# Differential attention block with sorted top-one routing over eight experts

A Trainium2 kernel in raw Bass, and a series of changes to it. Each change is traced through the code, then its result is given.

For eight batches the kernel projects rotated queries and keys, splits them into bf16 parts stored in DRAM, and computes masked differential attention over `PHASES` pipelined steps. The attention output is normalised, projected, layer-normed into `x1_all`, and routed to one of eight experts; `sort` on Pool scatters each token row to its expert's region of `x_sorted`. Slots of up to 256 sorted rows then pass through the expert network, a second layer norm (`mix`, `spread`, `normalise`) and a scatter to `out`. PE, ScalarE, VectorE, Pool and SP each run their own instruction stream, and hand-placed counting semaphores order every hand-over. During the phases PSUM is shared through a ring of three banks freed by `s_nfree`, a ring of four freed by `s_sfree`, and one bank, `pv_b`.

## The inputs

The reference program's inputs, by name, type and shape:

~~~text
L0_attn_x: float32 [8, 512, 128]
L0_attn_Wq: float32 [128, 128]
L0_attn_Wk: float32 [128, 64]
L0_attn_Wv: float32 [128, 64]
L0_attn_Wo: float32 [128, 128]
L0_attn_lambda_q1: float32 [4]
L0_attn_lambda_k1: float32 [4]
L0_attn_lambda_q2: float32 [4]
L0_attn_lambda_k2: float32 [4]
L0_attn_rms_w: float32 [8]
L0_ffn_router_w: float32 [128, 8]
L0_ffn_router_b: float32 [8]
L0_ffn_w1: float32 [8, 128, 1024]
L0_ffn_w2: float32 [8, 512, 128]
~~~

## The kernel

This version passes the check below. Parts that the changes do not touch are left out, as marked.

~~~python
import math
from contextlib import ExitStack
import numpy as np
import concourse.bass as bass
from concourse import mybir
F32 = mybir.dt.float32
BF16 = mybir.dt.bfloat16
U32 = mybir.dt.uint32
I32 = mybir.dt.int32
ALU = mybir.AluOpType
ACT = mybir.ActivationFunctionType
AX = mybir.AxisListType
B, T, E = 8, 512, 128
P = 128
H, KVH = 16, 8
HD = E // H // 2
NI = T // P
NX = 8
FFN = 512
NF = FFN // P
LAMBDA_INIT = 0.8 - 0.6 * math.exp(-0.3 * 12)
RMS_EPS, LN_EPS = 1e-6, 1e-5
MASKED = -1e30
BIG = 3e38
MINUS_ONES = float(np.uint32(0xBF80BF80).view(np.float32))
Q_PART = [0, 0, 0, 1, 1, 2]
K_PART = [0, 1, 2, 0, 1, 0]
TERMS = len(Q_PART)
L = 64
NB = T // L
KROWS = TERMS * HD
MAXROWS = 3
VW = 2 * HD + 1
SUPER = KVH // 2
NS = B * SUPER
CH = [0, 8, 1, 7, 2, 6, 3, 5, 4]
NC = len(CH)
NU = 2 * NC
LAG = 2
PHASES = NS + LAG
STEPS = [(0, 1), (2, 3), (3, 2), (4, 5), (5, 4), (6, 7), (7, 6), (8, 8)]
PIECES = [(0, 0, 256), (0, 256, T), (2, 448, T), (1, 64, 288), (1, 288, T), (4, 384, T), (3, 128, T), (5, 192, T),
          (6, 320, T), (7, 256, T)]
PV_AT = {3: [0], 5: [1, 2], 6: [3], 7: [4, 5], 8: [6]}
PV_TAIL_AT = {0: [7], 1: [8, 9]}
NPV = len(PIECES)
NEWTON = 15
SLOT = 256
NSLOT = B * T // SLOT + NX - 1
NTILE = B * T // P
PAD = T + SLOT
REGION = B * T + PAD
GROUP_BATCH = [B - 3, B - 2, B - 1]
FULL = [-((NX * (SLOT - 1) - T * (b + 1)) // SLOT) for b in GROUP_BATCH[:2]]
COUNT = [FULL[0], FULL[1] - FULL[0], NSLOT - FULL[1]]
FIRST = [0, FULL[0], FULL[1]]
BLOCKS = B * T // P + NX - 1 - 2 * FULL[1]
SHORT = 2 * COUNT[2] - BLOCKS
PAIRS = COUNT[2] - SHORT
ORDER = list(range(COUNT[2]))
COLUMN = list(range(FIRST[2])) + [FIRST[2] + i for i in ORDER]
WIDE = [2] * FIRST[2] + [2 if i < PAIRS else 1 for i in ORDER]
def before(j, steps):
    return sum(steps(i) for i in range(j))
def ln_before(j):
    return before(j, lambda i: 2 + 3 * WIDE[i])
def norm_before(j):
    return before(j, lambda i: WIDE[i])
def roots_before(j):
    return before(j, lambda i: 1 + WIDE[i])
def outs_before(j, par):
    return before(j, lambda i: 16 * WIDE[i] if i % 2 == par else 0)
SORTED_ROWS = NX * REGION + PAD
RING = 4
XW = E + 2
PAIR_USES = [(2, "turn_max", 1), (4, "turn_ot", 3)]
BATCH_USES = [(6, "q", -4), (8, "q2", -4), (2, "k", -3), (6, "k2", -3), (2, "v", -2)]
FOR_DVE = ("wo", "router", "rank")
CHAIN = {"turn_attn": (8, 8), "wo": (9, 8), "norm": (10, 3), "turn_x1": (10, 8), "router": (11, 2),
         "chances": (11, 6), "rank": (12, 2), "sort": (12, 6)}
CHAIN_SHORT = {"turn_attn": (8, 2), "wo": (8, 4), "norm": (8, 5), "turn_x1": (9, 1), "router": (9, 3),
               "chances": (9, 4), "rank": (9, 6), "sort": (9, 7)}
CHAIN_USES = ["turn_attn", "wo", "turn_x1", "router", "rank"]
TAIL = [("turn_ot", NS - 1)] + [(name, B - 1) for name in CHAIN_USES]
TAIL_NO = {use: n for n, use in enumerate(TAIL)}
JOBS = {"weigh": (6, 10, 3), "guess": (7, 4, 5), "stats": (9, 17, 6), "choose": (11, 9, 8), "chance": (12, 0, 2),
        "place": (12, 8, 3)}
JOBS_SHORT = {"stats": (8, 9), "choose": (9, 7), "chance": (9, 12), "place": (9, 13)}
def jobs_at(g, u):
    for b in range(B - 1):
        for name, (lag, first, steps) in JOBS.items():
            if b == B - 2 and name in JOBS_SHORT:
                lag, first = JOBS_SHORT[name]
                if (SUPER * b + lag, first) == (g, u):
                    for k in range(steps):
                        yield name, b, k
            else:
                k = (g - SUPER * b - lag) * NU + u - first
                if 0 <= k < steps:
                    yield name, b, k
def chain_at(name, g, t):
    for b in range(B - 1):
        lag, slot = (CHAIN_SHORT if b == B - 2 else CHAIN)[name]
        if (SUPER * b + lag, slot) == (g, t):
            return b
    return None
def uses(g, t):
    found = []
    for slot, name, lag in PAIR_USES:
        if slot == t and 0 <= g - lag < NS and (name, g - lag) not in TAIL_NO:
            found.append((name, g - lag))
    for slot, name, lag in BATCH_USES:
        b = (g - lag) // SUPER
        if slot == t and (g - lag) % SUPER == 0 and 1 <= b < B:
            found.append((name, b))
    for name in CHAIN_USES:
# ... lines 117 to 145 left out
NAT_NO, ST_NO, NAT_OUT, ST_OUT = rings()
NAT_RING, ST_RING = 3, 4
def build(nc, xT, x, wq, wv, wo, lam, rms, router_w, router_b, w12, c_rope, c_sign, c_ident, c_mask, c_tri, c_iota,
          c_rows, c_pad, out):
    with ExitStack() as ctx:
        def sb(name, shape, dt=F32):
            return ctx.enter_context(nc.sbuf_tensor(name, shape, dt))
        def bank(name, width=512):
            return ctx.enter_context(nc.psum_tensor(name, [P, width], F32))
        def sem(name):
            return ctx.enter_context(nc.semaphore(name))
        qk_parts = nc.dram_tensor("qk_parts", (B, 2, 2, SUPER * 2, TERMS, HD // 2, 4, T), BF16).ap()
        max_rows = nc.dram_tensor("max_rows", (NS, 2, 3, 2, 2, NB, L), BF16).ap()
        x_sorted = nc.dram_tensor("x_sorted", (SORTED_ROWS, XW), F32).ap()
# ... lines 160 to 217 left out
        BT = [P, NI, NX]
# ... lines 219 to 231 left out
        NG = max(COUNT)
# ... lines 233 to 252 left out
        NL = COUNT[2]
# ... lines 254 to 261 left out
        drow2 = sb("drow2", [P, 2, NX])
        base2 = sb("base2", [P, 2, NL])
        valid = sb("valid", [P, COUNT[2], SLOT // P], U32)
        es_i = sb("es_i", [P, NSLOT], I32)
        base_i = sb("base_i", [P, NSLOT], I32)
        pad_f = sb("pad_f", [P, NX])
        pad_i = sb("pad_i", [P, NX], I32)
        row_u = sb("row_u", [P, NSLOT, SLOT // P], U32)
        XS = RING * SLOT // P * XW
        wbuf = sb("wbuf", [P, RING, 3 * FFN])
        xr_flat = xr[:, :, :].rearrange("p i t -> p (i t)")
        xs = xr_flat[:, 0:XS].rearrange("p (n a d) -> p n a d", n=RING, a=SLOT // P)
        xst = xr_flat[:, XS:XS + 2 * SLOT].rearrange("p (n t) -> p n t", n=2)
        sa = sb("sa", [P, NF, SLOT])
        u_s = sb("u_s", [P, 2, NF, SLOT])
        ymix, ynorm = (sb(name, [P, 2, SLOT // P, E]) for name in ("ymix", "ynorm"))
        bst2 = sb("bst2", [P, SLOT // P, 6])
        bag2 = sb("bag2", [P, 2, SLOT // P, 2])
        var2 = sb("var2", [P, 2, SLOT // P])
        rstd2 = sb("rstd2", [P, 2, SLOT // P])
        shift2 = sb("shift2", [P, 2, SLOT // P])
        banks = [bank(f"bank{i}") for i in range(8)]
        nat_b, st_b, pv_b = banks[0:3], banks[3:7], banks[7]
        s_wq = sem("s_wq")
        s_wv = sem("s_wv")
        s_bits = sem("s_bits")
        s_sign = sem("s_sign")
        s_rope = sem("s_rope")
        s_const = sem("s_const")
        s_kminus = sem("s_kminus")
        s_xt = sem("s_xt")
        s_xn = sem("s_xn")
        s_half = sem("s_half")
        s_mzero = sem("s_mzero")
        s_vzero = sem("s_vzero")
        s_lam = sem("s_lam")
        s_lexp = sem("s_lexp")
        s_won = sem("s_won")
        s_first = sem("s_first")
        s_xr = sem("s_xr")
        s_split = [sem("s_split_q"), sem("s_split_k")]
        s_written = [sem("s_written_q"), sem("s_written_k")]
        s_vaug = sem("s_vaug")
        s_qd = [sem(f"s_qd{i}") for i in range(SUPER)]
# ... lines 306 to 324 left out
        s_tfree = sem("s_tfree")
        s_zero = sem("s_zero")
        s_rt = sem("s_rt")
        s_rexp = sem("s_rexp")
# ... lines 329 to 351 left out
        RT_STEPS = 12
        def wait(eng, s, n):
            if not isinstance(n, int) or n > 0:
                eng.wait_ge(s, n)
        def nat_wait(eng, no):
            if no >= NAT_RING:
                eng.wait_ge(s_nfree, NAT_OUT[no - NAT_RING])
        def st_wait(eng, no):
            if no >= ST_RING:
                eng.wait_ge(s_sfree, ST_OUT[no - ST_RING])
        def place(name, n):
            if (name, n) in TAIL_NO:
                return pv_b, s_tail, TAIL_NO[name, n], s_tfree
            if name in FOR_DVE:
                return nat_b[NAT_NO[name, n] % NAT_RING], s_nat, NAT_NO[name, n], s_nfree
            return st_b[ST_NO[name, n] % ST_RING], s_st, ST_NO[name, n], s_sfree
        def emptied(eng, name, n):
            if (name, n) in TAIL_NO:
                eng.wait_ge(s_tfree, TAIL_NO[name, n] + 1)
            elif name in FOR_DVE:
                eng.wait_ge(s_nfree, NAT_OUT[NAT_NO[name, n]])
            else:
                eng.wait_ge(s_sfree, ST_OUT[ST_NO[name, n]])
        def batch_of(g, lag):
            b = (g - lag) // SUPER
            return b if (g - lag) % SUPER == 0 and 0 <= b < B else None
        def over(a, shape, axis):
            return a.unsqueeze(axis).to_broadcast(shape)
        io_floor, io_ceil, io_j, io_row = (iota[:, 16 * i:16 * i + 16] for i in range(4))
        io_code, io_region = (iota[:, 64 + NX * i:64 + NX * i + NX] for i in range(2))
        io_upto = iota[:, 80:80 + NX * NX].rearrange("p (e f) -> p e f", e=NX)
        io_two, io_index = (iota[:, 144 + 32 * i:176 + 32 * i].rearrange("p (a k) -> p a k", a=2) for i in range(2))
        io_off = iota[:, 208:224]
        io_lane, io_p = iota[:, 224:224 + SLOT // P], iota[:, 226:227]
        io_token = iota[:, 227:227 + NTILE]
        consts = [(ident[:, :], c_ident), (wo_s[:, :], wo),
                  (lam_s[:, :, :].rearrange("p a d -> p (a d)"), lam.partition_broadcast(P)), (rms_s[:, :], rms),
                  (rw_s[:, :], router_w), (rb_s[:, :], router_b.partition_broadcast(P)),
                  (tri[:, :, :], c_tri), (iota[:, :], c_iota),
                  (row_u[:, :, :].rearrange("p j a -> p (j a)"), c_rows)]
        ALL_CONST = 16 * len(consts)
        TERMS_OF = [sorted(enumerate(parts_of), key=lambda of: of[1]) for parts_of in (Q_PART, K_PART)]
        PART_DONE = [1, 3, 4]
        HALF = [slice(0, T // 2), slice(T // 2, T)]
        def write_parts(eng, bn, a):
            for term, part in TERMS_OF[a]:
                wait(eng, s_split[a], 4 * bn + PART_DONE[part])
                eng.dma_start(qk_parts[bn, a, :, :, term].rearrange("f x d w t -> (f x) (d w) t"),
                              parts[:, a, part, :]).then_inc(s_written[a], 16)
        def group_of(s, r):
            return L * (s % SUPER // 2) + L // 2 * r
        def load_rows(eng, dst, s, a, done):
            for r in range(2):
                lo = group_of(s, r)
                eng.dma_start(dst[lo:lo + KROWS, s % 2].rearrange("p v j t -> p (v j t)"),
                              qk_parts[s // SUPER, a, :, 2 * (s % SUPER) + r].rearrange("f m d w t -> (m d) f (w t)"))\
                    .then_inc(done, 16)
        STORED = 16 * TERMS
        LOADED = 16 * 2
        MAXED = 16 * 2
        @block.sync
        def _(sp):
            def max_out(s):
                wait(sp, s_sfree, ST_OUT[ST_NO["turn_max", s]])
                for j in range(2):
                    sp.dma_start(max_rows[s, :, :, :, j].rearrange("r k v q l -> (r k v) q l"),
                                 mturn[:, L * j:L * j + L]).then_inc(s_mw, 16)
            def max_in(s):
                wait(sp, s_mw, 32 * (s + 1))
                for r in range(2):
                    lo = group_of(s, r) + KROWS
                    sp.dma_start(qd[lo:lo + MAXROWS, s % 2].rearrange("p v j t -> p (v j t)"),
                                 max_rows[s, r].rearrange("k v j q l -> k (v j q l)")).then_inc(s_mrow[s % SUPER], 16)
            sp.dma_start(xt_s[:, :], xT[:, 0]).then_inc(s_xt, 16)
            def operands(s):
                b, q = s // SUPER, s % SUPER
                if s >= SUPER:
                    wait(sp, s_st, ST_NO["exp", s - SUPER, NU - 1] + 1)
                for a, dst, done in ((1, kd, s_kd), (0, qd, s_qd)):
                    wait(sp, s_written[a], STORED * (b + 1))
                    load_rows(sp, dst, s, a, done[q])
            sp.wait_ge(s_xr, 4)
            sp.dma_start(bits[:, :, :], c_mask).then_inc(s_bits, 16)
            write_parts(sp, 0, 0)
# ... lines 436 to 459 left out
            def weights(j):
                if j in FIRST:
                    sp.wait_ge(s_es, FIRST.index(j) + 1)
                wait(sp, s_y, j - RING + 1)
                c = COLUMN[j]
                row = sp.value_load(es_i[0:1, c:c + 1], min_val=0, max_val=(NX - 1) * P)
                sp.dma_start(wbuf[:, j % RING, :], w12[bass.ds(row, P), :]).then_inc(s_wg[j % RING], 16)
# ... lines 467 to 469 left out
            for j in range(NSLOT):
# ... lines 471 to 478 left out
                if j in FIRST:
# ... lines 480 to 482 left out
                    wait(sp, s_base, i + 1)
                    wait(sp, s_scat[i], 16 * NI * (1 if i else GROUP_BATCH[0] + 1))
                if j >= RING:
                    wait(sp, s_ln, ln_before(j - RING) + 1 + WIDE[j - RING])
# ... lines 487 to 493 left out
        def _(pe):
            def nat_bank(s, u):
                return nat_b[NAT_NO["max", s, u] % NAT_RING]
            def st_bank(s, u):
                return st_b[ST_NO["exp", s, u] % ST_RING]
            def mask(bk, lo, h, wide, table, first, step, cols, start):
                for c in range(2):
                    pe.matmul(bk[L * c:L * c + L, :].rearrange("p (n t) -> p n t", t=L)[:, first:first + step * (wide - 1) + 1:step, cols],
                              unit_h[lo:lo + L // 2, h, :], table[lo:lo + L // 2, h, 0:wide, cols],
                              start=start, stop=True, skip_group_check=not start)
            def nat_mask(s, u):
                i = CH[u // 2]
                bk, lo = nat_bank(s, u), group_of(s, u % 2)
                first, step, wide = (NB - 1 - i, i, 2) if 0 < i < NB else (NB - 1, 1, 1)
                mask(bk, lo, 0, wide, mask_h, first, step, slice(0, L), True)
                mask(bk, lo, 1, wide, mask_h, first, step, slice(L // 2, L), False)
            def nat_part(s, u, second):
                i = CH[u // 2]
                bk, lo, wa = nat_bank(s, u), group_of(s, u % 2), L * (NB - i)
                n, cols, keys = (i - 1, slice(wa, T), T - wa) if second else (NB - 1 - i, slice(0, wa), wa)
                for c in range(2):
                    m = pe.matmul(bk[L * c:L * c + L, cols], qd[lo:lo + KROWS, s % 2, second, c, L * n:L * n + L],
                                  kd[lo:lo + KROWS, s % 2, second, c, 0:keys],
                                  start=False, stop=True, skip_group_check=True)
                return m
            def st_mask(s, u):
                i = CH[u // 2]
                bk, lo = st_bank(s, u), group_of(s, 1 - u % 2)
                step, wide = (NB - i, 2) if 0 < i < NB else (NB, 1)
                mask(bk, lo, 1, wide, turned_h, 0, step, slice(0, L), True)
                mask(bk, lo, 0, wide, turned_h, 0, step, slice(0, L // 2), False)
            def st_part(s, u, second):
                i = CH[u // 2]
                bk, lo, wa = st_bank(s, u), group_of(s, 1 - u % 2), L * (NB - i)
                n, cols, queries = (NB - i, slice(wa, T), slice(wa, T)) if second else (i, slice(0, wa), slice(L * i, T))
                for c in range(2):
                    m = pe.matmul(bk[L * c:L * c + L, cols],
                                  kd[lo:lo + KROWS + MAXROWS, s % 2, second, c, L * n:L * n + L],
                                  qd[lo:lo + KROWS + MAXROWS, s % 2, second, c, queries],
                                  start=False, stop=True, skip_group_check=True)
                return m
            def scores(g, u):
# ... lines 536 to 543 left out
                if has_st:
# ... lines 545 to 548 left out
                    st_mask(s, u)
                order = [0] if i == 0 else [1] if i == NB else [0, 1] if 2 * i > NB else [1, 0]
                for second in order:
                    if has_nat:
# ... lines 553 to 559 left out
            def pv(s, piece):
# ... lines 561 to 563 left out
                wait(pe, s_sfree, ST_OUT[ST_NO["exp", s, 2 * max(of) + 1]])
                if piece == 0:
                    wait(pe, s_ot, s)
                    if s % SUPER == 0 and s:
                        wait(pe, s_sfree, ST_OUT[ST_NO["v", s // SUPER]])
                for v in range(2):
                    pos = of[v]
                    kb = CH[pos] if v == 0 else NB - CH[pos]
                    for r in range(2):
                        t = 2 * v + r
                        back = L * kb if v == 0 else 0
                        m = pe.matmul(pv_b[32 * t:32 * t + 32, lo:hi], v_aug[:, vb, kv + v, kb, :],
                                      prob[:, pos, r, lo - back:hi - back],
                                      start=piece == 0, stop=True, skip_group_check=True)
                m.then_inc(s_pv, 1)
            def project(a, bk, cols):
                for c in range(4):
                    lo, f = 32 * c, c // 2
                    pe.matmul(bk[lo:lo + 32, cols], wq_s[:, 2 * a, lo:lo + 32], xr[:, 2 * f, cols], start=True, stop=False)
                for c in range(4):
                    lo, f = 32 * c, c // 2
                    m = pe.matmul(bk[lo:lo + 32, cols], wq_s[:, 2 * a + 1, lo:lo + 32], xr[:, 2 * f + 1, cols], start=False,
                                  stop=True)
                return m
            def project_v(bk):
                for i in range(NI):
                    m = pe.matmul(bk[:, L * i:L * i + L], xt_s[:, i * P:(i + 1) * P], wv_s[:, :], start=True, stop=True)
                return m
            def use(name, n):
                bk, done, no, _ = place(name, n)
                if (name, n) in TAIL_NO:
                    wait(pe, s_tfree, no)
                elif name in FOR_DVE:
                    nat_wait(pe, no)
                else:
                    st_wait(pe, no)
                if name == "turn_max":
# ... lines 601 to 619 left out
                elif name == "turn_x1":
                    wait(pe, s_x1, 4 * n + 4)
                    for i in range(NI):
                        m = pe.transpose(bk[:, i * P:(i + 1) * P], x1_all[:, NI * n + i, 0:E], ident[:, :])
                elif name == "router":
                    emptied(pe, "turn_x1", n)
# ... lines 626 to 644 left out
                else:
                    wait(pe, s_xr, 4 * (n + 1))
                    m = project("qk".index(name[0]), bk, HALF[len(name) - 1])
                m.then_inc(done, 1)
            pe.wait_ge(s_wq, 16)
            pe.wait_ge(s_sign, 2 + 16)
            pe.wait_ge(s_xr, 4)
            for a in range(2):
                project(a, banks[a], slice(0, T)).then_inc(s_first, 1)
            pe.wait_ge(s_wv, 16)
            project_v(banks[4]).then_inc(s_first, 1)
            pe.wait_ge(s_bits, 16)
            pe.wait_ge(s_vaug, 4)
            for a in range(2):
                pe.wait_ge(s_split[a], 2)
            for g in range(PHASES):
                for t in range(NC):
# ... lines 662 to 671 left out
            def turn_x(j):
                k, n = j // RING, j % RING
                if j == 0:
                    wait(pe, s_sfree, ST_OUT[-1])
                wait(pe, s_xs[n], 16 * (k + 1))
                wait(pe, s_xst, j)
                for a in range(WIDE[j]):
                    m = pe.transpose(banks[4][:, a * P:(a + 1) * P], xs[:, n, a, 0:E], ident[:, :])
                m.then_inc(s_xturn, 1)
# ... lines 681 to 741 left out
        def _(act):
            nc.scalar.dma_start(wq_s[:, :, :], wq).then_inc(s_wq, 16)
            nc.scalar.dma_start(sign[:, :, :], c_sign).then_inc(s_sign, 16)
            nc.scalar.dma_start(rope[:, :, :], c_rope).then_inc(s_rope, 16)
            nc.scalar.dma_start(wv_s[:, :], wv).then_inc(s_wv, 16)
            def exp(s, u):
                pos, r = u // 2, 1 - u % 2
                no = ST_NO["exp", s, u]
                wait(act, s_st, no + 1)
                if s:
                    piece = max(n for n in range(NPV) if pos in STEPS[PIECES[n][0]])
                    wait(act, s_pv, NPV * (s - 1) + piece + 1)
                nc.scalar.activation(prob[:, pos, r, :], st_b[no % ST_RING][:, :], ACT.Exp,
                                     scale=HD ** -0.5).then_inc(s_sfree, 1)
            def take_v(src, bn, done):
                for j in range(2):
                    for h in range(2):
                        nc.scalar.activation(v_aug[L * j:L * j + L, bn % 2, :, h:NB:2, VW * j:VW * j + 2 * HD],
                                             src[L * h:L * h + L, 0:NI * L]
                                             .rearrange("p (i k v) -> p k i v", k=KVH, v=2 * HD),
                                             ACT.Copy).then_inc(done, 1)
            def take(name, n):
                if name in FOR_DVE:
                    return
                bk, done, no, free = place(name, n)
                wait(act, done, no + 1)
                if name == "v":
                    wait(act, s_pv, NPV * SUPER * (n - 1))
# ... lines 770 to 784 left out
                elif name[0] in "qk":
                    a, cols = "qk".index(name[0]), HALF[len(name) - 1]
                    wait(act, s_split[a], 4 * n)
                    dst, src = rot[:, a, cols], bk[:, cols]
                else:
# ... lines 790 to 793 left out
            def chances(b):
                wait(act, s_rt, RT_STEPS * b + 2)
                wait(act, s_rt, RT_STEPS * (b - 1) + 9)
                nc.scalar.activation(chance[:, :, :].rearrange("p i e -> p (i e)"),
                                     less[:, :, :].rearrange("p i e -> p (i e)"), ACT.Exp).then_inc(s_rexp, 1)
            def take_ot(s):
                wait(act, s_pv, NPV * (s + 1))
                nc.scalar.activation(ot[:, :], pv_b[:, :], ACT.Copy).then_inc(s_ot, 1)
            def part(a, k):
                if k == 0:
                    wait(act, s_first, a + 1)
                wait(act, s_split[a], 2 * k)
                nc.scalar.activation(parts[:, a, k, :], (banks[a][:, :], rest[:, a, :])[k], ACT.Copy)\
                    .then_inc(s_split[a], 1)
            part(0, 0)
            part(0, 1)
            part(1, 0)
            for term, of in TERMS_OF[1]:
                if term == 1:
                    part(1, 1)
                wait(act, s_split[1], PART_DONE[of])
                act.dma_start(qk_parts[0, 1, :, :, term].rearrange("f x d w t -> (f x) (d w) t"), parts[:, 1, of, :])\
                    .then_inc(s_written[1], 16)
            act.wait_ge(s_first, 3)
            act.wait_ge(s_vzero, 3)
# ... lines 819 to 837 left out
            def normalise(j):
                n = j % RING
                wait(act, s_rs2, roots_before(j + 1))
                wait(act, s_outs[n % 2], outs_before(j, j % 2))
                for a in range(WIDE[j]):
                    nc.scalar.activation(ynorm[:, n % 2, a, :], ymix[:, n % 2, a, :], ACT.Identity,
                                         bias=shift2[:, n % 2, a:a + 1],
                                         scale=rstd2[:, n % 2, a:a + 1]).then_inc(s_norm, 1)
            def silu(j):
                for f in range(NF):
                    if (j, f) == (3, NF - 1):
                        chances(B - 1)
                    wait(act, s_h, NF * j + f + 1)
                    wait(act, s_u, NF * (j - 1) + f + 1)
                    nc.scalar.activation(sa[:, f, 0:P * WIDE[j]], banks[f][:, 0:P * WIDE[j]], ACT.Silu).then_inc(s_silu, 1)
# ... lines 853 to 870 left out
        def _(pool):
# ... lines 872 to 875 left out
            for j in range(2):
                pool.wait_ge(s_vzero, j + 1)
                pool.memset(v_aug[L * j:L * j + L, :, :, :, VW * j + 2 * HD:VW * j + VW]
                            .rearrange("p b k n v -> p (b k n) v"), 1.0).then_inc(s_vzero, 1)
            def turn(bn, i):
                wait(pool, s_xt, 16 * (bn + 1))
                if i == 0 and bn > 1:
                    wait(pool, s_st, ST_NO["k2", bn - 1] + 1)
                nc.gpsimd.tensor_tensor(xr[:, i, :], xt_s[:, :], rope[:, i, :], ALU.mult).then_inc(s_xr, 1)
            def split(bn, a, k):
                wait(pool, s_split[a], 4 * bn + k)
                if k == 0:
                    wait(pool, s_sfree, ST_OUT[ST_NO[("q2", "k2")[a], bn]])
                if k != 1:
                    wait(pool, s_written[a], STORED * bn)
                if k == 0:
                    m = nc.gpsimd.tensor_copy(parts[:, a, 0, :], rot[:, a, :])
# ... lines 893 to 896 left out
                else:
                    m = nc.gpsimd.tensor_tensor(parts[:, a, 2, :], rest[:, a, :], parts[:, a, 1, :], ALU.subtract)
                m.then_inc(s_split[a], 1)
            def split_max(s):
                src = mt[:, s % 2, :, :, :].rearrange("p r v q -> p r (v q)")
# ... lines 902 to 913 left out
            NH = NI * KVH * 2
            def over_total(b):
                wait(pool, s_rl, 3 * b + 3)
                wait(pool, s_post, 4 * b)
                nc.gpsimd.tensor_tensor(at[:, :, :],
                                        on_s[:, :, :, :, :].rearrange("p i k r (j v) -> p (i k r j) v", v=VW)
                                        [:, :, 0:2 * HD],
                                        rl[:, :].unsqueeze(2).to_broadcast([P, 2 * NH, 2 * HD]), ALU.mult)\
                    .then_inc(s_post, 1)
            def difference(b):
                wait(pool, s_post, 4 * b + 1)
                pair = at[:, :, :].rearrange("p (n j) v -> p n j v", j=2)
                nc.gpsimd.tensor_tensor(dif[:, :, :], pair[:, :, 0, :], pair[:, :, 1, :], ALU.add).then_inc(s_post, 1)
            def square(b):
                wait(pool, s_post, 4 * b + 2)
                nc.gpsimd.tensor_tensor(sq[:, :, :], dif[:, :, :], dif[:, :, :], ALU.mult).then_inc(s_post, 1)
# ... lines 930 to 941 left out
            def rms_norm(b):
                wait(pool, s_newton, NEWTON * (b + 1))
                wait(pool, s_post, 4 * b + 3)
                if b:
                    wait(pool, s_sfree, ST_OUT[ST_NO["turn_attn", b - 1]])
                nc.gpsimd.tensor_tensor(dn[:, :, :], dif[:, :, :],
                                        rinv[:, :].unsqueeze(2).to_broadcast([P, NH, 2 * HD]), ALU.mult)\
                    .then_inc(s_post, 1)
            def layer_norm(b):
                wait(pool, s_bn, 8 * b + 8)
                wait(pool, s_rstd, 2 * b)
                wait(pool, s_x1, 4 * b)
                nc.gpsimd.tensor_scalar(vare[:, :], bag[:, :, 1], LN_EPS, None, ALU.add).then_inc(s_rstd, 1)
                wait(pool, s_rstd, 2 * b + 1)
                nc.gpsimd.tensor_tensor(rstd[:, :], vare[:, :], half[:, 0:NI], ALU.pow).then_inc(s_rstd, 1)
                wait(pool, s_rstd, 2 * b + 2)
                for i in range(NI):
                    nc.gpsimd.tensor_scalar(x1_all[:, NI * b + i, 0:E], res[:, i, :], bag[:, i, 0:1], rstd[:, i:i + 1],
                                            ALU.subtract, ALU.mult).then_inc(s_x1, 1)
            def sort(b):
                wait(pool, s_x1, NI * (b + 1))
                pool.wait_ge(s_zero, 3)
                wait(pool, s_rt, RT_STEPS * b + 10)
                wait(pool, s_pos, b + 1)
                if b == B - 1:
                    wait(pool, s_padded, 16 * NX)
                for n in range(NI * b, NI * b + NI):
                    nc.gpsimd.indirect_dma_start(out=x_sorted,
                                                 out_offset=bass.IndirectOffsetOnAxis(pos_u[:, n:n + 1], 0),
                                                 in_=x1_all[:, n, :], in_offset=None)\
                        .then_inc(s_scat[max(0, b - GROUP_BATCH[0])], 16)
            pool.wait_ge(s_vzero, 3)
            for g in range(PHASES):
                for t in range(NC):
                    if t == 0 and 0 <= g - 1 < NS:
                        split_max(g - 1)
                    for a in range(2):
                        b = batch_of(g, a - 3)
                        if b and t < 4:
                            split(b, a, t)
                    b = batch_of(g, -4)
                    if b and t < 4:
                        turn(b, t)
                    b = batch_of(g, 6)
                    if b is not None:
                        if t == 6:
                            over_total(b)
                        if t == 7:
                            difference(b)
                    b = batch_of(g, 7)
                    if b is not None and t == 1:
                        square(b)
                    if b is not None and t == 5:
                        inverse_root(b)
                    if b is not None and t == 6:
                        rms_norm(b)
                    b = chain_at("norm", g, t)
# ... lines 999 to 1003 left out
            def scatter(j):
                pool.wait_ge(s_norm, norm_before(j + 1))
                for a in range(WIDE[j]):
                    nc.gpsimd.indirect_dma_start(out=out, out_offset=bass.IndirectOffsetOnAxis(row_u[:, j, a:a + 1], 0),
                                                 in_=ynorm[:, j % 2, a, :], in_offset=None)\
                        .then_inc(s_outs[j % 2], 16)
            def spread(j):
                par, w = j % 2, WIDE[j]
                pool.wait_ge(s_ln, ln_before(j + 1))
                wait(pool, s_norm, norm_before(j - 1))
                nc.gpsimd.tensor_tensor(rstd2[:, par, 0:w], var2[:, par, 0:w], half[:, 0:w], ALU.pow).then_inc(s_rs2, 1)
                pool.wait_ge(s_rs2, roots_before(j) + 1)
                for a in range(w):
                    nc.gpsimd.tensor_scalar(shift2[:, par, a:a + 1], bag2[:, par, a, 0:1], rstd2[:, par, a:a + 1],
                                            -1.0, ALU.mult, ALU.mult).then_inc(s_rs2, 1)
# ... lines 1019 to 1037 left out
        def _(dve):
            V = nc.vector
            V.memset(cnt[:, 0, :], 0.0).then_inc(s_zero, 1)
            V.memset(last[:, NX:NX + 1], 0.0).then_inc(s_zero, 1)
            V.memset(row0[:, NX:NX + 1], float(NX * REGION)).then_inc(s_mzero, 1)
            V.memset(row02[:, :, NX:NX + 1], float(NX * REGION)).then_inc(s_mzero, 1)
            def first_rest(a, k):
                wait(dve, s_split[a], 2 * k + 1)
                src, dst = ((banks[a][:, :], rest[:, a, :]), (rest[:, a, :], parts[:, a, 2, :]))[k]
                V.tensor_tensor(dst, src, parts[:, a, k, :], ALU.subtract).then_inc(s_split[a], 1)
            dve.wait_ge(s_sign, 16)
            dve.wait_ge(s_wq, 16)
            for a in range(2):
                V.tensor_tensor(wq_s[:, 2 * a + 1, :], wq_s[:, 2 * a + 1, :], sign[:, 0, :], ALU.mult)\
                    .then_inc(s_sign, 1)
            dve.wait_ge(s_rope, 16)
            dve.wait_ge(s_xt, 16)
            for i in range(4):
                V.tensor_tensor(xr[:, i, :], xt_s[:, :], rope[:, i, :], ALU.mult).then_inc(s_xr, 1)
            V.memset(mr[:, :, :, :, :].rearrange("p a r i n -> p (a r i n)"), -BIG).then_inc(s_mzero, 1)
            for a in range(2):
                for k in range(2):
                    first_rest(a, k)
            NH = NI * KVH * 2
            def head_constants():
# ... lines 1063 to 1072 left out
                V.tensor_scalar(wo_n[:, :], wo_s[:, :], rms_c[:, 0:1], None, ALU.mult).then_inc(s_won, 1)
                V.tensor_copy(x1_all[:, :, E + 1].bitcast(U32), io_token).then_inc(s_zero, 1)
            def first_guess(b, k):
                n = NEWTON * b
# ... lines 1077 to 1104 left out
            def row_max(s, u):
                no, i = NAT_NO["max", s, u], CH[u // 2]
                if u < 2:
                    wait(dve, s_mt, 2 * (s - 1))
                wait(dve, s_nat, no + 1)
                V.tensor_reduce(mr[:, s % 2, u % 2, i, i:i + NB],
                                nat_b[no % NAT_RING][:, :].rearrange("p (n t) -> p n t", t=L), AX.X, ALU.max)\
                    .then_inc(s_nfree, 1)
            def pair_max(s):
                wait(dve, s_nfree, NAT_OUT[NAT_NO["max", s, NU - 1]])
                wait(dve, s_msp, 4 * (s - 2) + 2)
                V.tensor_reduce(mt[:, s % 2, :, 0, ::-1], mr[:, s % 2, :, 0:NB, 0:NB], AX.X, ALU.max).then_inc(s_mt, 1)
                V.tensor_reduce(mt[:, s % 2, :, 1, :], mr[:, s % 2, :, 1:NC, NB:2 * NB], AX.X, ALU.max).then_inc(s_mt, 1)
            def take(name, n):
                if name not in FOR_DVE:
                    return
                bk, done, no, free = place(name, n)
                wait(dve, done, no + 1)
                if name == "wo":
                    wait(dve, s_xn, 16 * (n + 1))
# ... lines 1125 to 1127 left out
                elif name == "router":
                    wait(dve, s_rt, RT_STEPS * n)
                    V.tensor_tensor(logit[:, :, :], bk[:, :].rearrange("p (i d) -> p i d", i=NI)[:, :, 0:NX],
                                    over(rb_s[:, :], BT, 1), ALU.add).then_inc(free, 1)
                else:
                    if n in GROUP_BATCH:
                        V.tensor_copy(total[:, n - GROUP_BATCH[0], :], bk[:, NI * NX:NI * NX + NX]).then_inc(s_total, 1)
                    V.tensor_tensor(coded[:, :, :], bk[:, 0:NI * NX].rearrange("p (i e) -> p i e", i=NI),
                                    over(io_region, BT, 1), ALU.add).then_inc(free, 1)
            def stats(b, k):
                if k < NI:
                    emptied(dve, "wo", b)
                    V.bn_stats(bst[:, k, :], res[:, k, :]).then_inc(s_bn, 1)
                else:
                    wait(dve, s_bn, 8 * b + 4)
                    if k == NI:
                        dve.nop(nofuse=True)
                    for i in (2 * (k - NI), 2 * (k - NI) + 1):
                        V.bn_aggr(bag[:, i, :], bst[:, i, :]).then_inc(s_bn, 1)
            def choose(b, k):
# ... lines 1148 to 1153 left out
                    wait(dve, s_rexp, b)
                    V.tensor_tensor(less[:, :, :], logit[:, :, :], over(rmax[:, :], BT, 2), ALU.subtract)\
                        .then_inc(s_rt, 1)
                elif k == 2:
                    V.tensor_tensor(coded[:, :, :], logit[:, :, :], over(rmax[:, :], BT, 2), ALU.is_equal)\
                        .then_inc(s_rt, 1)
                elif k == 3:
                    V.tensor_tensor(place_f[:, :, :], coded[:, :, :], over(io_code, BT, 1), ALU.mult).then_inc(s_rt, 1)
                elif k == 4:
                    V.tensor_reduce(rtop[:, :], place_f[:, :, :], AX.X, ALU.max).then_inc(s_rt, 1)
                elif k == 5:
                    V.tensor_tensor(new, place_f[:, :, :], over(rtop[:, :], BT, 2), ALU.is_equal).then_inc(s_rt, 1)
                elif k == 6:
                    V.tensor_reduce(cnt4[:, :], new.rearrange("p i e -> p e i"), AX.X, ALU.add).then_inc(s_rt, 1)
                else:
                    dve.wait_ge(s_zero, 3)
                    V.tensor_tensor(cnt[:, b + 1, :], cnt[:, b, :], cnt4[:, :], ALU.add).then_inc(s_rt, 1)
            def chance_of(b, k):
                wait(dve, s_rt, RT_STEPS * b + 8 + k)
                if k == 0:
                    wait(dve, s_rexp, b + 1)
                    V.tensor_reduce(rsum[:, :], chance[:, :, :], AX.X, ALU.add).then_inc(s_rt, 1)
                else:
                    V.reciprocal(x1_all[:, NI * b:NI * b + NI, E], rsum[:, :]).then_inc(s_rt, 1)
            def place_of(b, k):
                wait(dve, s_rt, RT_STEPS * b + 10 + k)
                if k == 0:
                    emptied(dve, "rank", b)
                    V.tensor_tensor(place_f[:, :, :], coded[:, :, :], chosen[:, b % 2, :, :], ALU.mult)\
                        .then_inc(s_rt, 1)
                elif k == 1:
                    V.tensor_reduce(pos_f[:, :], place_f[:, :, :], AX.X, ALU.add).then_inc(s_rt, 1)
                else:
                    V.tensor_copy(pos_u[:, NI * b:NI * b + NI], pos_f[:, :]).then_inc(s_pos, 1)
                    if b in GROUP_BATCH[:2]:
                        group(GROUP_BATCH.index(b))
            def job(name, b, k):
# ... lines 1191 to 1198 left out
                elif name == "chance":
                    chance_of(b, k)
                else:
                    place_of(b, k)
            group_steps = [0]
            def step(ins):
                group_steps[0] += 1
                ins.then_inc(s_group, 1)
                dve.wait_ge(s_group, group_steps[0])
# ... lines 1208 to 1331 left out
            def last_variance():
                wait(dve, s_bn, 8 * B)
                wait(dve, s_rstd, 2 * b7)
                V.tensor_scalar(vare[:, :], bag[:, :, 1], LN_EPS, None, ALU.add).then_inc(s_rstd, 1)
            def last_norm():
                wait(dve, s_rstd, 2 * B)
                for i in range(NI):
                    V.tensor_scalar(x1_all[:, NI * b7 + i, 0:E], res[:, i, :], bag[:, i, 0:1], rstd[:, i:i + 1],
                                    ALU.subtract, ALU.mult).then_inc(s_x1, 1)
            def take_x(j):
                wait(dve, s_xturn, j + 1)
                wait(dve, s_h, NF * (j - 1))
                V.tensor_copy(xst[:, j % 2, 0:P * WIDE[j]], banks[4][:, 0:P * WIDE[j]]).then_inc(s_xst, 1)
            def mix(j):
# ... lines 1346 to 1360 left out
                for a in range(w):
                    V.bn_stats(bst2[:, a, :], ymix[:, par, a, :]).then_inc(s_ln, 1)
                wait(dve, s_ln, m + 1 + 2 * w)
                dve.nop(nofuse=True)
# ... lines 1365 to 1421 left out
def kernel(L0_attn_x, L0_attn_Wq, L0_attn_Wk, L0_attn_Wv, L0_attn_Wo, L0_attn_lambda_q1, L0_attn_lambda_k1,
# ... lines 1423 to 1460 left out
    arrays = {
# ... lines 1462 to 1465 left out
        "rms": np.tile(np.asarray(L0_attn_rms_w), H)[:, None],
# ... lines 1467 to 1477 left out
    args = [nc.dram_tensor(k, v.shape, mybir.dt.from_np(v.dtype), kind="ExternalInput").ap()
            for k, v in arrays.items()]
    args.append(nc.dram_tensor("out_dram", (B * T + NSLOT * SLOT, E), F32, kind="ExternalOutput").ap())
# ... lines 1481 to 1484 left out
~~~

## The check

Each version is built for the chip and then run in the instruction-level simulator with its race detector on. The run must end, and the outputs must be finite and agree with the reference within bounds. A version can fail by a data race (a PSUM bank conflict among them), a semaphore race, a deadlock, NaN or inf, wrong values, a read of memory that it has not written, or a refusal by the build. The simulator fills memory that was never written with NaN and refuses most reads of bytes that still belong to an earlier tile.

## Change 1, to the kernel above

~~~diff
--- before.py
+++ after.py
@@ -72,7 +72,7 @@
     return before(j, lambda i: 16 * WIDE[i] if i % 2 == par else 0)
 SORTED_ROWS = NX * REGION + PAD
 RING = 4
-XW = E + 2
+XW = 3 * E // 2
 PAIR_USES = [(2, "turn_max", 1), (4, "turn_ot", 3)]
 BATCH_USES = [(6, "q", -4), (8, "q2", -4), (2, "k", -3), (6, "k2", -3), (2, "v", -2)]
 FOR_DVE = ("wo", "router", "rank")
@@ -274,7 +274,8 @@
         xst = xr_flat[:, XS:XS + 2 * SLOT].rearrange("p (n t) -> p n t", n=2)
         sa = sb("sa", [P, NF, SLOT])
         u_s = sb("u_s", [P, 2, NF, SLOT])
-        ymix, ynorm = (sb(name, [P, 2, SLOT // P, E]) for name in ("ymix", "ynorm"))
+        ymix, ynorm = (rope[:, 2 * i:2 * i + 2, :].rearrange("p n (a d) -> p n a d", a=T // E)[:, :, 0:SLOT // P, :]
+                       for i in range(2))
         bst2 = sb("bst2", [P, SLOT // P, 6])
         bag2 = sb("bag2", [P, 2, SLOT // P, 2])
         var2 = sb("var2", [P, 2, SLOT // P])
@@ -960,7 +961,7 @@
                                             ALU.subtract, ALU.mult).then_inc(s_x1, 1)
             def sort(b):
                 wait(pool, s_x1, NI * (b + 1))
-                pool.wait_ge(s_zero, 3)
+                pool.wait_ge(s_zero, 4)
                 wait(pool, s_rt, RT_STEPS * b + 10)
                 wait(pool, s_pos, b + 1)
                 if b == B - 1:
@@ -971,6 +972,8 @@
                                                  in_=x1_all[:, n, :], in_offset=None)\
                         .then_inc(s_scat[max(0, b - GROUP_BATCH[0])], 16)
             pool.wait_ge(s_vzero, 3)
+            pool.memset(x1_all[:, :, E + 2:XW], 0.0).then_inc(s_zero, 1)
+            pool.wait_ge(s_zero, 1)
             for g in range(PHASES):
                 for t in range(NC):
                     if t == 0 and 0 <= g - 1 < NS:
@@ -1166,7 +1169,7 @@
                 elif k == 6:
                     V.tensor_reduce(cnt4[:, :], new.rearrange("p i e -> p e i"), AX.X, ALU.add).then_inc(s_rt, 1)
                 else:
-                    dve.wait_ge(s_zero, 3)
+                    dve.wait_ge(s_zero, 4)
                     V.tensor_tensor(cnt[:, b + 1, :], cnt[:, b, :], cnt4[:, :], ALU.add).then_inc(s_rt, 1)
             def chance_of(b, k):
                 wait(dve, s_rt, RT_STEPS * b + 8 + k)
~~~

The change widens `XW` to `3 * E // 2`, places `ymix` and `ynorm` inside `rope`, and adds a Pool memset of the new `x1_all` columns, with `s_zero` waits of 1 after it and 4 later. Two things are to be checked: whether `pool.wait_ge(s_zero, 1)` is sound while Pool and Vector both increment `s_zero`, and whether every read of `rope` is ordered before `ymix` and `ynorm` are written.

`s_zero` takes three printed increments from Vector: the memset of `cnt[:, 0, :]`, the memset of `last[:, NX:NX + 1]`, and the `io_token` copy in `head_constants`. A fourth comes from Pool's new memset. Vector's `cnt` memset opens its stream with no wait in front; Pool's memset stands behind `pool.wait_ge(s_vzero, 3)`. No printed line orders the two. `pool.wait_ge(s_zero, 1)` can therefore be met by the `cnt` memset alone, while Pool's own memset is still unfinished. One threshold has two possible releasers on two engines, which is a semaphore race.

A chip would not be harmed here. The new columns are read by the scatter in `sort`, behind `pool.wait_ge(s_zero, 4)`, which needs all four increments.

`rope` is read 4 times by Vector and 28 times by `turn`, each read counted on `s_xr`. PE waits for 32 in `use("q", 7)`, ahead of `turn_x(0)`, which starts the slots that fill `ymix` and `ynorm`. That place holds; the build fails the check at the first.

Verdict: it fails with a semaphore race.

Result: the version failed with a semaphore race.

~~~text
SemaphoreRace: Pool (I-17141) waits for semaphore $152 s_zero >= 1, which can be met by DVE (I-18378) (incremented it to 1) and also by Pool (I-17139) (incremented it to 3): on hardware the wait may pass after either.
~~~

## Change 2, to the kernel above

~~~diff
--- before.py
+++ after.py
@@ -72,7 +72,7 @@
     return before(j, lambda i: 16 * WIDE[i] if i % 2 == par else 0)
 SORTED_ROWS = NX * REGION + PAD
 RING = 4
-XW = E + 2
+XW = 3 * E // 2
 PAIR_USES = [(2, "turn_max", 1), (4, "turn_ot", 3)]
 BATCH_USES = [(6, "q", -4), (8, "q2", -4), (2, "k", -3), (6, "k2", -3), (2, "v", -2)]
 FOR_DVE = ("wo", "router", "rank")
@@ -274,7 +274,8 @@
         xst = xr_flat[:, XS:XS + 2 * SLOT].rearrange("p (n t) -> p n t", n=2)
         sa = sb("sa", [P, NF, SLOT])
         u_s = sb("u_s", [P, 2, NF, SLOT])
-        ymix, ynorm = (sb(name, [P, 2, SLOT // P, E]) for name in ("ymix", "ynorm"))
+        ymix, ynorm = (rope[:, 2 * i:2 * i + 2, :].rearrange("p n (a d) -> p n a d", a=T // E)[:, :, 0:SLOT // P, :]
+                       for i in range(2))
         bst2 = sb("bst2", [P, SLOT // P, 6])
         bag2 = sb("bag2", [P, 2, SLOT // P, 2])
         var2 = sb("var2", [P, 2, SLOT // P])
@@ -960,7 +961,7 @@
                                             ALU.subtract, ALU.mult).then_inc(s_x1, 1)
             def sort(b):
                 wait(pool, s_x1, NI * (b + 1))
-                pool.wait_ge(s_zero, 3)
+                pool.wait_ge(s_zero, 4)
                 wait(pool, s_rt, RT_STEPS * b + 10)
                 wait(pool, s_pos, b + 1)
                 if b == B - 1:
@@ -971,6 +972,7 @@
                                                  in_=x1_all[:, n, :], in_offset=None)\
                         .then_inc(s_scat[max(0, b - GROUP_BATCH[0])], 16)
             pool.wait_ge(s_vzero, 3)
+            pool.memset(x1_all[:, :, E + 2:XW], 0.0).then_inc(s_zero, 1)
             for g in range(PHASES):
                 for t in range(NC):
                     if t == 0 and 0 <= g - 1 < NS:
~~~

The change widens `XW`, places `ymix` and `ynorm` inside `rope`, adds a Pool memset of the new `x1_all` columns that increments `s_zero`, and raises the wait in `sort` to 4. Two things are to be checked: whether `dve.wait_ge(s_zero, 3)` in `choose` still guarantees a zeroed `cnt`, and whether every read of `rope` is ordered before `ymix` and `ynorm` are written.

Four printed increments of `s_zero` exist: Vector's `cnt` memset, `last` memset and token copy, and Pool's memset. `choose` works on `logit`, which `take("router", 0)` writes after PE's router matmuls; those follow `turn_x1`, which waited `s_x1` for 4 from `layer_norm(0)`. That Pool work comes after the memset, and each Q7 core is strict FIFO, so Pool's increment is in. Pool adds one, so a count of 3 needs two of Vector's three increments. Vector's queue is strict FIFO too, and the `cnt` memset is the first instruction in it, so its increment is among the two. The 3 is thus reached with `cnt` zeroed, whether or not the token copy has counted. `sort`, which needs the token and zero columns, waits for all 4.

Each read of `rope`, 4 on Vector and 28 in `turn`, increments `s_xr`. PE's `use("q", 7)` waits for 32 inside the phase loop, before `turn_x(0)`. `mix(0)` handles that turned slot, and `normalise(0)` waits through `spread(0)` on `mix(0)`. Both buffers are written after the last read. The wider `XW` makes `XS` 1536, and `xst` ends at 2048, within the four `T`-column rows of `xr`.

Verdict: it passes the check.

Result: the version passed the check.

## Change 3, on top of change 2

~~~diff
--- before.py
+++ after.py
@@ -972,7 +972,6 @@
                                                  in_=x1_all[:, n, :], in_offset=None)\
                         .then_inc(s_scat[max(0, b - GROUP_BATCH[0])], 16)
             pool.wait_ge(s_vzero, 3)
-            pool.memset(x1_all[:, :, E + 2:XW], 0.0).then_inc(s_zero, 1)
             for g in range(PHASES):
                 for t in range(NC):
                     if t == 0 and 0 <= g - 1 < NS:
@@ -1168,7 +1167,7 @@
                 elif k == 6:
                     V.tensor_reduce(cnt4[:, :], new.rearrange("p i e -> p e i"), AX.X, ALU.add).then_inc(s_rt, 1)
                 else:
-                    dve.wait_ge(s_zero, 3)
+                    dve.wait_ge(s_zero, 4)
                     V.tensor_tensor(cnt[:, b + 1, :], cnt[:, b, :], cnt4[:, :], ALU.add).then_inc(s_rt, 1)
             def chance_of(b, k):
                 wait(dve, s_rt, RT_STEPS * b + 8 + k)
~~~

The change removes the Pool memset of `x1_all[:, :, E + 2:XW]` with its `s_zero` increment, and raises the `s_zero` wait in `choose` from 3 to 4. Two things are to be checked: whether the increments of `s_zero` that remain reach the 4 awaited in `choose` and `sort`, and whether every column of `x1_all` that `sort` scatters has been written.

With Pool's memset gone, the printed increments of `s_zero` are Vector's `cnt` memset, its `last` memset and the token copy in `head_constants`, so the count ends at 3. `choose` and `sort` both await 4. `JOBS` starts `choose` for batch 0 at g = 11, u = 9, so its step k = 7 falls at g = 11, u = 16, and there Vector stops for good.

Vector's queue is strict FIFO, so `pair_max(11)`, which needs the row maxima up to u = 17, never runs. `s_nfree` stops rising, and PE, which may fill only `NAT_RING` = 3 banks ahead, parks in `nat_wait`. `s_st` then stops, and `exp` on ScalarE waits for it. No stalled engine holds a fourth increment of `s_zero`, so the machine deadlocks.

`XW` is 192, and the printed writers of `x1_all` cover columns `0:E`, `E` and `E + 1`; columns 130 to 191 are unwritten, yet `sort` scatters whole rows. This second fault is never reached: `sort(0)` has its own wait for 4, and its `s_pos` comes from Vector behind the blocked step.

Verdict: it deadlocks.

Result: the version deadlocked.

~~~text
DeadlockException: Deadlock detected!
simulate(): machine quiescent with 42 timeline(s) still parked — deadlock:
  core 0 I-15298: parked on SemWait { wait: SyncWait { sync_type: semaphore, id: 139, ant_name: Some("s_st"), wait_mode: sem_ge_imm, wait_value: Some(220), wait_reg: None }, receive_overhead_ns: 4 }
  core 0 I-17413: parked on SemWait { wait: SyncWait { sync_type: semaphore, id: 132, ant_name: Some("s_mt"), wait_mode: sem_ge_imm, wait_value: Some(24), wait_reg: None }, receive_overhead_ns: 8 }
  core 0 I-18969: parked on SemWait { wait: SyncWait { sync_type: semaphore, id: 152, ant_name: Some("s_zero"), wait_mode: sem_ge_imm, wait_value: Some(4), wait_reg: None }, receive_overhead_ns: 7 }
[cut]
~~~
